# Weight-splitting low halves: computation moved from the Vector engine to GpSimd, with a constant scale tile and one new semaphore

A Trainium2 kernel in raw Bass, reviewed for correctness before it was run.

## The reference

~~~python
import numpy as np
import jax
import jax.numpy as jnp
def _softmax(x, axis=-1):
    return jax.nn.softmax(x, axis=axis)
def _gelu(x):
    return jax.nn.gelu(x, approximate=True)
def _silu(x):
    return jax.nn.silu(x)
def _sigmoid(x):
    return jax.nn.sigmoid(x)
def _layernorm(x, axis=-1, eps=1e-05):
    m = jnp.mean(x, axis=axis, keepdims=True)
    v = jnp.var(x, axis=axis, keepdims=True)
    return (x - m) / jnp.sqrt(v + eps)
def _scatter_add(tgt, idx, src, axis=0):
    return tgt.at[idx].add(src)
def _segment_sum(src, seg, n):
    return jax.ops.segment_sum(src, seg, n)
kernel_name = 'mk_cond_resid_d4_seqx_r4_6d897b'
def setup_inputs(seed: int=0):
    np.random.seed(seed)
    _w = jnp.asarray
    def _rec_inputs():
        import jax
        import jax.numpy as jnp
        _rk = jax.random.key(seed)
        x = 8.748e-05 + 1 * jax.random.normal(jax.random.fold_in(_rk, 1), (4, 512, 512), jnp.float32)
        _lenS = 512 - jax.random.randint(jax.random.fold_in(_rk, 7), (4,), 0, max(1, 512 // 4) + 1, jnp.int32)
        _lenS2 = 512 - jax.random.randint(jax.random.fold_in(_rk, 8), (4,), 0, max(1, 512 // 4) + 1, jnp.int32)
        fside_BxSx1_0 = -0.00499425 + 1.0058 * jax.random.normal(jax.random.fold_in(_rk, 11), (4, 512, 1), jnp.float32)
        cond_2048 = 0.00513981 + 1.0024 * jax.random.normal(jax.random.fold_in(_rk, 12), (4, 512), jnp.float32)
        return (x, fside_BxSx1_0, cond_2048)
    x, fside_BxSx1_0, cond_2048 = _rec_inputs()
    def _L0_cond_setup():
        import jax, jax.numpy as jnp
        import numpy as np
        G, N, K = (16, 512, 5120)
        key = jax.random.key(seed)
        k1, k2, k3 = jax.random.split(key, 3)
        return {'emb_s': jax.random.normal(k1, (G, N, 1), dtype=jnp.float32), 'emb_t': jax.random.normal(k2, (G, 1, N), dtype=jnp.float32), 'attention_weights': jax.random.normal(k3, (G, N, N), dtype=jnp.float32), 'k': K}
    _L0_cond_all = _L0_cond_setup()
    _L0_cond_in = {k: v for k, v in _L0_cond_all.items() if k in ()}
    del _L0_cond_all
    def _L1_cond_setup():
        import jax, jax.numpy as jnp
        import numpy as np
        HEADS = 16
        EPS = 1e-06
        def _rms_norm(x, g):
            xf = x.astype(jnp.float32)
            y = xf * jax.lax.rsqrt(jnp.mean(xf * xf, axis=-1, keepdims=True) + EPS)
            return y.astype(x.dtype) * g
        key = jax.random.key(seed)
        ks = jax.random.split(key, 6)
        b, n, dim, emb_dim = (4, 512, 512, 512)
        d_head = dim // HEADS
        return {'x': jax.random.normal(ks[0], (b, n, dim), jnp.float32), 'emb': jax.random.normal(ks[1], (b, 1, emb_dim), jnp.float32), 'W_emb': jax.random.normal(ks[2], (emb_dim, 2 * dim), jnp.float32) * emb_dim ** (-0.5), 'b_emb': jnp.zeros((2 * dim,), jnp.float32), 'g_norm': jnp.ones((dim,), jnp.float32), 'W_qkv': jax.random.normal(ks[3], (dim, 3 * dim), jnp.float32) * dim ** (-0.5), 'g_q': jnp.ones((d_head,), jnp.float32), 'g_k': jnp.ones((d_head,), jnp.float32), 'W_out': jax.random.normal(ks[4], (dim, dim), jnp.float32) * dim ** (-0.5)}
    _L1_cond_all = _L1_cond_setup()
    _L1_cond_in = {k: v for k, v in _L1_cond_all.items() if k in ('W_emb', 'b_emb', 'g_norm', 'W_qkv', 'g_q', 'g_k', 'W_out')}
    del _L1_cond_all
    def _L2_cond_setup():
        import jax, jax.numpy as jnp
        import numpy as np
        DT = 0.01
        EPSILON = 0.08
        ALPHA = 0.7
        BETA = 0.8
        CLAMP = 20.0
        B, T, N = (64, 128, 512)
        def _derivative(q, p, drive, coupling, bias):
            i_couple = jnp.tanh(q) @ coupling.T
            dq = q - q ** 3 / 3.0 - p + drive + i_couple + bias
            dp = EPSILON * (q + ALPHA - BETA * p)
            return (dq, dp)
        def _rk4_step(q, p, drive, coupling, bias):
            dq1, dp1 = _derivative(q, p, drive, coupling, bias)
            dq2, dp2 = _derivative(q + 0.5 * DT * dq1, p + 0.5 * DT * dp1, drive, coupling, bias)
            dq3, dp3 = _derivative(q + 0.5 * DT * dq2, p + 0.5 * DT * dp2, drive, coupling, bias)
            dq4, dp4 = _derivative(q + DT * dq3, p + DT * dp3, drive, coupling, bias)
            q_next = q + DT / 6.0 * (dq1 + 2 * dq2 + 2 * dq3 + dq4)
            p_next = p + DT / 6.0 * (dp1 + 2 * dp2 + 2 * dp3 + dp4)
            q_next = jnp.clip(q_next, -CLAMP, CLAMP)
            p_next = jnp.clip(p_next, -CLAMP, CLAMP)
            return (q_next, p_next)
        key = jax.random.key(seed)
        k1, k2, k3, k4 = jax.random.split(key, 4)
        return {'q0': jax.random.normal(k1, (B, N), dtype=jnp.float32), 'p0': jax.random.normal(k2, (B, N), dtype=jnp.float32), 'input_drive_seq': jax.random.normal(k3, (B, T, N), dtype=jnp.float32), 'coupling': jax.random.normal(k4, (N, N), dtype=jnp.float32) * 0.01, 'bias': jnp.zeros((N,), dtype=jnp.float32)}
    _L2_cond_all = _L2_cond_setup()
    _L2_cond_in = {k: v for k, v in _L2_cond_all.items() if k in ('coupling', 'bias')}
    del _L2_cond_all
    def _L3_cond_setup():
        import jax, jax.numpy as jnp
        import numpy as np
        B, T, D = (16, 128, 512)
        key = jax.random.key(seed)
        k0, k1, k2, k3 = jax.random.split(key, 4)
        scale = 1.0 / np.sqrt(D)
        return {'initial_state': jax.random.normal(k0, (B, D), jnp.float32), 'inputs': jax.random.normal(k1, (B, T, D), jnp.float32), 'W_ih': jax.random.normal(k2, (D, 3 * D), jnp.float32) * scale, 'W_hh': jax.random.normal(k3, (D, 3 * D), jnp.float32) * scale, 'b_ih': jnp.zeros((3 * D,), jnp.float32), 'b_hh': jnp.zeros((3 * D,), jnp.float32)}
    _L3_cond_all = _L3_cond_setup()
    _L3_cond_in = {k: v for k, v in _L3_cond_all.items() if k in ('W_ih', 'W_hh', 'b_ih', 'b_hh')}
    del _L3_cond_all
    return {'x': x, 'fside_BxSx1_0': fside_BxSx1_0, 'cond_2048': cond_2048, 'L1_cond_W_emb': _L1_cond_in['W_emb'], 'L1_cond_b_emb': _L1_cond_in['b_emb'], 'L1_cond_g_norm': _L1_cond_in['g_norm'], 'L1_cond_W_qkv': _L1_cond_in['W_qkv'], 'L1_cond_g_q': _L1_cond_in['g_q'], 'L1_cond_g_k': _L1_cond_in['g_k'], 'L1_cond_W_out': _L1_cond_in['W_out'], 'L2_cond_coupling': _L2_cond_in['coupling'], 'L2_cond_bias': _L2_cond_in['bias'], 'L3_cond_W_ih': _L3_cond_in['W_ih'], 'L3_cond_W_hh': _L3_cond_in['W_hh'], 'L3_cond_b_ih': _L3_cond_in['b_ih'], 'L3_cond_b_hh': _L3_cond_in['b_hh']}
def reference(x, fside_BxSx1_0, cond_2048, L1_cond_W_emb, L1_cond_b_emb, L1_cond_g_norm, L1_cond_W_qkv, L1_cond_g_q, L1_cond_g_k, L1_cond_W_out, L2_cond_coupling, L2_cond_bias, L3_cond_W_ih, L3_cond_W_hh, L3_cond_b_ih, L3_cond_b_hh):
    import jax
    import jax.numpy as jnp
    def _L0_cond_ref(emb_s, emb_t, attention_weights, k):
        import jax, jax.numpy as jnp
        import numpy as np
        G, N, K = (16, 512, 5120)
        g, n = (emb_s.shape[0], emb_s.shape[1])
        adj = emb_s * emb_t
        att = jax.nn.softmax(attention_weights, axis=-1) * (1.0 / np.sqrt(n).astype(np.float32))
        adj = adj * att
        diag = jnp.arange(n)
        adj = adj.at[:, diag, diag].set(-jnp.inf)
        flat = adj.reshape(g, n * n)
        _, idx = jax.lax.top_k(flat, k)
        rows = jnp.arange(g)[:, None]
        out = jnp.zeros((g, n * n), dtype=adj.dtype).at[rows, idx].set(1.0)
        return out.reshape(g, n, n)
    def _L1_cond_ref(x, emb, W_emb, b_emb, g_norm, W_qkv, g_q, g_k, W_out):
        import jax, jax.numpy as jnp
        import numpy as np
        HEADS = 16
        EPS = 1e-06
        def _rms_norm(x, g):
            xf = x.astype(jnp.float32)
            y = xf * jax.lax.rsqrt(jnp.mean(xf * xf, axis=-1, keepdims=True) + EPS)
            return y.astype(x.dtype) * g
        b, n, dim = x.shape
        h = HEADS
        d = dim // h
        scale_shift = emb @ W_emb + b_emb
        scale, shift = jnp.split(scale_shift, 2, axis=-1)
        xn = _rms_norm(x, g_norm) * (1.0 + scale) + shift
        qkv = xn @ W_qkv
        qkv = qkv.reshape(b, n, 3, h, d)
        q, k, v = jnp.moveaxis(qkv, 2, 0)
        q = jnp.swapaxes(q, 1, 2)
        k = jnp.swapaxes(k, 1, 2)
        v = jnp.swapaxes(v, 1, 2)
        q = _rms_norm(q, g_q)
        k = _rms_norm(k, g_k)
        logits = jnp.einsum('bhqd,bhkd->bhqk', q, k) * d ** (-0.5)
        attn = jax.nn.softmax(logits, axis=-1)
        o = jnp.einsum('bhqk,bhkd->bhqd', attn, v)
        o = jnp.swapaxes(o, 1, 2).reshape(b, n, dim)
        return o + o @ W_out
    def _L2_cond_ref(q0, p0, input_drive_seq, coupling, bias):
        import jax, jax.numpy as jnp
        import numpy as np
        DT = 0.01
        EPSILON = 0.08
        ALPHA = 0.7
        BETA = 0.8
        CLAMP = 20.0
        B, T, N = (64, 128, 512)
        def _derivative(q, p, drive, coupling, bias):
            i_couple = jnp.tanh(q) @ coupling.T
            dq = q - q ** 3 / 3.0 - p + drive + i_couple + bias
            dp = EPSILON * (q + ALPHA - BETA * p)
            return (dq, dp)
        def _rk4_step(q, p, drive, coupling, bias):
            dq1, dp1 = _derivative(q, p, drive, coupling, bias)
            dq2, dp2 = _derivative(q + 0.5 * DT * dq1, p + 0.5 * DT * dp1, drive, coupling, bias)
            dq3, dp3 = _derivative(q + 0.5 * DT * dq2, p + 0.5 * DT * dp2, drive, coupling, bias)
            dq4, dp4 = _derivative(q + DT * dq3, p + DT * dp3, drive, coupling, bias)
            q_next = q + DT / 6.0 * (dq1 + 2 * dq2 + 2 * dq3 + dq4)
            p_next = p + DT / 6.0 * (dp1 + 2 * dp2 + 2 * dp3 + dp4)
            q_next = jnp.clip(q_next, -CLAMP, CLAMP)
            p_next = jnp.clip(p_next, -CLAMP, CLAMP)
            return (q_next, p_next)
        drive_tbn = jnp.swapaxes(input_drive_seq, 0, 1)
        def scan_fn(carry, drive):
            q, p = carry
            q, p = _rk4_step(q, p, drive, coupling, bias)
            return ((q, p), q)
        (_, _), q_trace_tbn = jax.lax.scan(scan_fn, (q0, p0), drive_tbn)
        return jnp.swapaxes(q_trace_tbn, 0, 1)
    def _L3_cond_ref(initial_state, inputs, W_ih, W_hh, b_ih, b_hh):
        import jax, jax.numpy as jnp
        import numpy as np
        B, T, D = (16, 128, 512)
        def cell(h, x):
            gi = x @ W_ih + b_ih
            gh = h @ W_hh + b_hh
            i_r, i_z, i_n = jnp.split(gi, 3, axis=-1)
            h_r, h_z, h_n = jnp.split(gh, 3, axis=-1)
            r = jax.nn.sigmoid(i_r + h_r)
            z = jax.nn.sigmoid(i_z + h_z)
            n = jnp.tanh(i_n + r * h_n)
            h_new = (1.0 - z) * n + z * h
            return (h_new, h_new)
        xs = jnp.swapaxes(inputs, 0, 1)
        _, hs = jax.lax.scan(cell, initial_state, xs)
        return jnp.swapaxes(hs, 0, 1)
    x = x + _L0_cond_ref(fside_BxSx1_0, cond_2048[:, None, :], x, 5120)
    x = x + _L1_cond_ref(x, cond_2048[:, None, :], L1_cond_W_emb, L1_cond_b_emb, L1_cond_g_norm, L1_cond_W_qkv, L1_cond_g_q, L1_cond_g_k, L1_cond_W_out)
    x = x + _L2_cond_ref(cond_2048, cond_2048, x, L2_cond_coupling, L2_cond_bias)
    x = x + _L3_cond_ref(cond_2048, x, L3_cond_W_ih, L3_cond_W_hh, L3_cond_b_ih, L3_cond_b_hh)
    return x
_drawn_inputs = setup_inputs
def setup_inputs(seed=0):
    import zlib
    import numpy as np
    out = dict(_drawn_inputs(seed))
    spreads = {'L1_cond_b_emb': (0.0, 0.1),
     'L1_cond_g_norm': (1.0, 0.2),
     'L1_cond_g_q': (1.0, 0.6),
     'L1_cond_g_k': (1.0, 0.6),
     'L2_cond_bias': (0.0, 0.1),
     'L3_cond_b_ih': (0.0, 0.687),
     'L3_cond_b_hh': (0.0, 0.8)}
    factors = {}
    for name, (base, spread) in spreads.items():
        noise = np.random.default_rng([zlib.crc32(name.encode()), seed]).standard_normal(out[name].shape)
        drawn = base * np.exp(spread * noise) if base else spread * noise
        out[name] = jnp.asarray(drawn.astype(out[name].dtype))
    for name, factor in factors.items():
        out[name] = (out[name] * factor).astype(out[name].dtype)
    return out
~~~

## The kernel before

This version passed the check below.

Parts that the change does not touch are left out, as marked.

~~~python
from contextlib import ExitStack
import concourse.bass as bass
from concourse import mybir
F32 = mybir.dt.float32
F16 = mybir.dt.float16
BF16 = mybir.dt.bfloat16
I32 = mybir.dt.int32
ALU = mybir.AluOpType
ACT = mybir.ActivationFunctionType
AX_X = mybir.AxisListType.X
P = 128
NB, T, D = 4, 512, 512
KC = D // P
TC = T // P
NT = NB * TC
S16 = KC * NB
HEADS, DH = 16, 32
TOPK = 5120
DIAGONAL = -3.0e38
C_QKV, C_OUT, C_IH, C_HH, C_CPL, C_ALL = 0, 1536, 2048, 3584, 5120, 5632
W_PIECE = C_ALL // 4
DT, EPSILON, ALPHA, BETA, CLAMP = 0.01, 0.08, 0.7, 0.8, 20.0
C_STAGE = [0.5 * DT, 0.5 * DT, DT, DT / 6.0]
W_SCALE = 128.0
GB = 8
NG = T // GB
LAG = 2
GH_CUT = [0, 0, 32, 64, 96]
GI_CUT = [0, 0] + [min(96, 14 * k) for k in range(1, GB)]
CPL_EARLY = 16
PRE = 19
PRE_AT = [0, 5, 9, 13]
def mixed_scan_kernel(nc, x, side, condT, cond, W_emb, b_emb, g_norm, g_qk, W_all, bias_l2, b_gates, out, dbg=None):
    ctx = ExitStack()
    with ctx:
        def sb(name, shape, dt=F32):
            return ctx.enter_context(nc.sbuf_tensor(name, shape, dt))
        def sem(name):
            return ctx.enter_context(nc.semaphore(name))
        bank = [ctx.enter_context(nc.psum_tensor(f"bank{i}", [P, 512], F32)) for i in range(8)]
        R_X = sb("R_X", [P, 8192])
        R_A = sb("R_A", [P, 12288])
        R_B = sb("R_B", [P, 4096])
        R_T = sb("R_T", [P, (T + 1) * S16])
        R_H = sb("R_H", [P, 6144])
        W_Q = sb("W_Q", [P, 2, KC, 1536], F16)
        W_O = sb("W_O", [P, 2, KC, 512], F16)
        X = R_X[:, :].rearrange("p (b t d) -> p b t d", b=NB, t=TC)
        ADJ = R_A[:, 0:8192].rearrange("p (b t d) -> p b t d", b=NB, t=TC)
        ADJ_B = R_A[:, 0:8192].rearrange("p (b n) -> p b n", b=NB)
        TRUNC = R_A[:, 8192:12288].bitcast(BF16).rearrange("p (b n) -> p b n", b=NB)
        MASK = R_B[:, 0:2048].bitcast(F16).rearrange("p (u n) -> p u n", u=2)
        TB = R_B[:, 2048:4096].rearrange("p (b d) -> p b d", b=NB)
        STG = R_T[:, 0:2 * W_PIECE].rearrange("p (u n) -> p u n", u=2)
        HALF = R_T[:, 2 * W_PIECE:4 * W_PIECE].bitcast(F16).rearrange("p (u h n) -> p u h n", u=2, h=2)
        WE = R_H[:, 0:4096].rearrange("p (k n) -> p k n", k=KC)
        X1T = R_T[:, 0:T * 16].rearrange("p (t c b) -> p t c b", t=T, c=KC)
        X1F = R_T[:, 0:(T + 1) * 16].rearrange("p (t s) -> p t s", t=T + 1)
        W_HH = R_X[:, 0:6144].bitcast(F16).rearrange("p (h k n) -> p h k n", h=2, k=KC)
        W_CP = R_X[:, 6144:8192].bitcast(F16).rearrange("p (h k n) -> p h k n", h=2, k=KC)
        W_IH = R_A[:, 0:6144].bitcast(F16).rearrange("p (h k n) -> p h k n", h=2, k=KC)
        W16 = nc.dram_tensor("w16_scratch", (P, 2, KC, C_ALL), F16, kind="Internal").ap()
        QKD = nc.dram_tensor("qk_scratch", (8, 2, P, T), F16, kind="Internal").ap()
        W16F = W16.rearrange("p h k n -> p h (k n)")
        XN = R_H[:, 0:2048].bitcast(F16).rearrange("p (h k n) -> p h k n", h=2, k=KC)
        OTH = XN
        OT = R_H[:, 2048:4096].rearrange("p (c n) -> p c n", c=KC)
        XB = OT
        QKH = R_H[:, 4096:5120].bitcast(F16).rearrange("p (u h n) -> p u h n", u=2, h=2)
        xnf = R_H[:, 5120:6144].rearrange("p (u n) -> p u n", u=2)
        XH = R_B[:, 0:2048].rearrange("p (t d) -> p t d", t=TC)
        PT = R_B[:, :].rearrange("p (u k n) -> p u k n", u=2, k=KC)
        QS = R_A[:, 0:4096].bitcast(F16).rearrange("p (h n) -> p h n", h=HEADS)
        KS = R_A[:, 4096:8192].bitcast(F16).rearrange("p (h n) -> p h n", h=HEADS)
        V = R_A[:, 8192:12288].rearrange("p (t h e) -> p t h e", t=TC, h=HEADS)
        X1V = R_T[:, 0:T * S16].rearrange("p (t c b) -> p c b t", t=T, c=KC)
        sqf = sb("sqf", [P, 2, 512])
        sd = sb("sd", [P, 2, 512])
        qn = sb("qn", [P, 2, 512])
        identf = sb("identf", [P, P])
        blk32 = sb("blk32", [P, P])
        ident16 = sb("ident16", [P, P], F16)
        ones16 = sb("ones16", [P, 2 * KC * GB * NB], F16)
        M16 = sb("M16", [P, 2, TC, 32], F16)
        sideT = sb("sideT", [P, NT])
        bemb = sb("bemb", [P, 8])
        gn = sb("gn", [P, KC])
        gqk = sb("gqk", [P, 2])
        gqs = sb("gqs", [P, 2])
        mod_a = sb("mod_a", [P, KC, NB])
        mod_b = sb("mod_b", [P, KC, NB])
        nmx = sb("nmx", [P, NT])
        esum = sb("esum", [P, NT])
        rsum = sb("rsum", [P, NT])
        rsc = sb("rsc", [P, NT])
        bitf = sb("bitf", [P, 32])
        biti = sb("biti", [P, 32], I32)
        key = sb("key", [P, NB], I32)
        zero = sb("zero", [P, NB], I32)
        cand = sb("cand", [P, NB], I32)
        addb = sb("addb", [P, NB], I32)
        c16 = sb("c16", [P, NB], F16)
        ssx = sb("ssx", [P, NT])
        stdx = sb("stdx", [P, NT])
        rstd = sb("rstd", [P, NT])
        eps = sb("eps", [P, 1])
        candf = cand[:, :].bitcast(F32)
        sx = [sem(f"x_loaded_{b}") for b in range(NB)]
        s_par = sem("small_loaded")
        s_we = sem("w_emb_loaded")
        s_tb = sem("cond_loaded")
        s_const = sem("constants_ready")
        s_iota = sem("identity_steps")
        s_max = sem("score_max")
        s_exp = sem("score_exp")
        s_rs = sem("score_scales")
        s_adj = sem("scores_ready")
        s_diag = sem("diagonal_out")
        s_trunc = sem("scores_truncated")
        s_mask = sem("mask_ready")
        s_mused = sem("mask_counted")
        s_c16 = sem("counts_copied")
        s_tot = sem("totals_ready")
        s_add = sem("bit_decided")
        s_key = sem("key_ready")
        s_cand = sem("candidate_ready")
        s_bits = sem("bit_table")
        s_wld = [sem(f"piece_loaded_{u}") for u in range(2)]
        s_whi = sem("piece_hi")
        s_wlo = sem("piece_lo")
        s_wst = [sem(f"piece_stored_{u}") for u in range(2)]
        s_wq = sem("projection_weights")
        s_emb = sem("scale_shift_done")
        s_mod = sem("modulation")
        s_modt = sem("modulation_steps")
        s_x0 = sem("x0_ready")
        s_kv = sem("key_value_constants")
        s_xb = sem("x_rows_copied")
        s_ss = sem("row_squares")
        s_std = sem("row_std")
        s_rstd = sem("row_rstd")
        s_xhat = sem("x_hat")
        s_raw = sem("x_transposed")
        s_rawE = sem("x_transposed_out")
        s_xT = sem("x_hat_transposed")
        s_xnf = sem("x_normed")
        s_xnh = sem("x_normed_hi")
        s_xn = sem("x_normed_halves")
        s_qk = sem("qk_projected")
        s_sqf = sem("qk_squared")
        s_ssq = sem("qk_squares_summed")
        s_sd = sem("qk_std")
        s_rr = sem("qk_rstd")
        s_qn = sem("qk_normed")
        s_qh = sem("qk_hi")
        s_ql = sem("qk_lo")
        s_qks = [sem(f"qk_stacked_{c}") for c in range(8)]
        s_qst = [sem(f"qk_stored_{u}") for u in range(2)]
        s_v = sem("v_projected")
        s_ve = sem("v_ready")
        s_a = sem("logits_rows")
        s_mx = sem("row_max")
        s_mt = sem("max_transposed")
        s_mc = sem("max_stacked")
        s_st = sem("logits_columns")
        s_e = sem("attention_weights")
        s_av = sem("values_summed")
        s_oe = sem("values_sums_read")
        s_ri = sem("softmax_sums")
        s_ao = sem("attention_out")
        s_oh = sem("attention_hi")
        s_ol = sem("attention_lo")
# ... lines 173 to 178 left out
        BIASB = sb("BIASB", [P, 12, GB * NB])
        ones = sb("ones", [P, GB * NB])
        TT = sb("TT", [P, KC, 2, NB], F16)
        HH = sb("HH", [P, KC, 2, NB], F16)
# ... lines 183 to 217 left out
        Z = sb("Z", [P, 128])
        QP = bank[0][:, 0:S16]
# ... lines 220 to 222 left out
        CPL = bank[1][:, 0:32].rearrange("p (h j b) -> p h j b", h=2, j=KC)
        GHN = bank[2][:, 0:64].rearrange("p (h n b) -> p h n b", h=2, n=8)
        GHZ = bank[5][:, 0:32].rearrange("p (h n b) -> p h n b", h=2, n=4)
        GI = [bank[i][:, 0:256].rearrange("p (n h c) -> p n h c", n=4, h=2) for i in (3, 4, 6)]
# ... lines 227 to 269 left out
        GH_MM = [(half, k, wblk + j, slot + j)
                 for slot, wblk in ((0, 8), (4, 0), (8, 4)) for half in (1, 0) for j in range(4) for k in range(KC)]
        GI_MM = [(half, k, wblk + j) for wblk in (0, 4, 8) for j in range(4) for half in (1, 0) for k in range(KC)]
        def groups(eng, body):
            for g in range(4):
                body(g, True, g >= 1, g >= LAG, g > LAG)
            with eng.Fori(0, (NG - 4) // 2) as i:
                body(i * 2 + 4, True, True, True, True)
                body(i * 2 + 5, True, True, True, True)
            body(NG, False, True, True, True)
            body(NG + 1, False, False, True, True)
        SPLIT_MM = [(hw, hx, c) for hw, hx in ((0, 0), (0, 1), (1, 0)) for c in range(KC)]
        ST_BANK = [2, 3, 4]
        PROJ_BANK = [0, 1, 5, 2]
        PIECES = 4 * KC
        block = ctx.enter_context(nc.Block())
        @block.tensor
        def _(pe):
# ... lines 288 to 369 left out
            count(4, 0)
            with pe.Fori(0, 14) as i:
                count(i * 2 + 5, 1)
                count(i * 2 + 6, 0)
            count(33, 0, True)
            with pe.Fori(0, 16) as i:
                count(i * 2 + 34, 1)
                count(i * 2 + 35, 0)
            pe.wait_ge(s_wq, 32)
            pe.wait_ge(s_kv, 2)
            with pe.Fori(0, NB) as b:
                for src, first, ready, read, done in ((XH, 3, s_xhat, s_xnf, s_xT), (XB, 6, s_xb, s_rawE, s_raw)):
                    pe.wait_ge(ready, b * 4 + 4)
# ... lines 383 to 498 left out
        def _(act):
# ... lines 500 to 547 left out
            def weight_hi(i, u, first=False):
                act.wait_ge(s_wld[u], i * 16 + 16)
                if not first:
                    act.wait_ge(s_wst[u], i * 16)
                act.activation(HALF[:, u, 0, :], STG[:, u, :], ACT.Copy, scale=W_SCALE).then_inc(s_whi, 1)
            for e in range(2):
                copy_counts(e, e % 2)
            for u in range(2):
                weight_hi(0, u, True)
            for e in range(2, 5):
                copy_counts(e, e % 2)
            with act.Fori(0, 7) as i:
                copy_counts(i * 4 + 5, 1)
                copy_counts(i * 4 + 6, 0)
# ... lines 562 to 565 left out
            copy_counts(33, 0)
            with act.Fori(0, 16) as i:
                copy_counts(i * 2 + 34, 1)
                copy_counts(i * 2 + 35, 0)
# ... lines 570 to 578 left out
            act.wait_ge(s_rstd, 1)
            with act.Fori(0, NB) as b:
                for t in range(TC):
                    act.activation(XH[:, t, :], X[:, b, t, :], ACT.Copy,
# ... lines 583 to 589 left out
                for cc in range(10):
                    if cc < 8:
# ... lines 592 to 594 left out
                        act.activation(sqf[:, cc % 2, :], bank[PROJ_BANK[cc % 4]][:, :], ACT.Square,
                                       scale=1.0 / W_SCALE).then_inc(s_sqf, 1)
                    if 1 <= cc <= 8:
                        act.wait_ge(s_ssq, b * 8 + cc)
# ... lines 599 to 607 left out
                    if 4 <= cc < 8:
                        t = cc - 4
                        act.wait_ge(s_v, b * 4 + (t + 1))
                        act.activation(V[:, t, :, 0:DH], bank[3 + t % 2][:, :].rearrange("p (h d) -> p h d", h=HEADS),
                                       ACT.Copy, scale=1.0 / W_SCALE).then_inc(s_ve, 1)
                def attention_hi(c):
                    act.wait_ge(s_ao, b * 4 + (c + 1))
# ... lines 615 to 645 left out
        def _(v):
            def evacuate_gi(g, gate, first):
                src = GI[gate]
                v.wait_ge(s_gim, g * 3 - 2 + gate)
                if gate == 0 and not first:
                    v.wait_ge(s_gic, g - 1)
                v.scalar_tensor_tensor(out=gie[:, :, :], in0=src[:, :, 1, :], scalar=1.0 / W_SCALE,
                                       in1=BIASB[:, 4 * gate:4 * gate + 4, :], op0=ALU.mult, op1=ALU.add).then_inc(s_gie, 1)
                v.wait_ge(s_gie, g * 3 - 2 + gate)
                v.scalar_tensor_tensor(out=GIn[:, 4 * gate:4 * gate + 4, :], in0=src[:, :, 0, :], scalar=1.0 / W_SCALE,
                                       in1=gie[:, :, :], op0=ALU.mult, op1=ALU.add).then_inc(s_gin, 1)
            def tanh_low(count):
                v.wait_ge(s_tf, count)
                v.tensor_tensor(TT[:, :, 1, :], v4(tf[:, :]), TT[:, :, 0, :], ALU.subtract).then_inc(s_t2, 1)
            def gru_n(m, t):
                v.wait_ge(s_rn, m + 1)
# ... lines 662 to 678 left out
            def cubic(count, c, q_s):
                v.wait_ge(s_sq, count)
                return v.scalar_tensor_tensor(out=ncub[:, :], in0=sq[:, :], scalar=c, in1=q_s,
                                              op0=ALU.subtract, op1=ALU.mult)
            def gru_z_half(m, t):
                v.wait_ge(s_ghz, m + 1)
                v.scalar_tensor_tensor(out=v4(zg1[:, :]), in0=GHZ[:, 1], scalar=1.0 / W_SCALE,
                                       in1=GIc[:, 8:12, t * NB:(t + 1) * NB], op0=ALU.mult, op1=ALU.add).then_inc(s_zg1, 1)
            def gru_z(m):
                v.wait_ge(s_zg1, m + 1)
                v.scalar_tensor_tensor(out=v4(zg[:, :]), in0=GHZ[:, 0], scalar=1.0 / W_SCALE,
                                       in1=v4(zg1[:, :]), op0=ALU.mult, op1=ALU.add).then_inc(s_zg, 1)
            def scan_group(g, rk, gi, gru, tail):
                for k in range(GB):
# ... lines 693 to 701 left out
                    for s in range(4):
# ... lines 703 to 723 left out
                        if rk and s == 1:
                            v.tensor_tensor(e1[:, :], zz[1], zc[:, :], ALU.subtract)
                        if rk and s == 2:
                            v.scalar_tensor_tensor(out=e2[:, :], in0=zz[2], scalar=2.0, in1=e1[:, :],
# ... lines 728 to 736 left out
                        if gru and last:
# ... lines 738 to 740 left out
                            v.scalar_tensor_tensor(out=nr1[:, :].rearrange("p (n b) -> p n b", b=NB), in0=GHN[:, 1],
                                                   scalar=1.0 / W_SCALE, in1=GIc[:, 0:8, k * NB:(k + 1) * NB],
                                                   op0=ALU.mult, op1=ALU.add).then_inc(s_nr1, 1)
                        if rk:
# ... lines 745 to 752 left out
                        if gru and last:
                            v.wait_ge(s_nr1, m + 1)
                            v.scalar_tensor_tensor(out=nr[:, :].rearrange("p (n b) -> p n b", b=NB), in0=GHN[:, 0],
                                                   scalar=1.0 / W_SCALE, in1=nr1[:, :].rearrange("p (n b) -> p n b", b=NB),
                                                   op0=ALU.mult, op1=ALU.add).then_inc(s_nr, 1)
                        if after and first:
# ... lines 759 to 767 left out
                        if rk:
                            b_done = done(v.tensor_tensor(base[:, :], gq[:, :], ncub[:, :], ALU.subtract))
                        if after and first:
                            gru_z_half(m - 1, (k - 1) % GB)
# ... lines 772 to 780 left out
                        if rk:
                            v.wait_ge(s_cp, n * 4 + (s + 1))
                            v.wait_ge(s_pre, b_done)
                            u_done = done(v.scalar_tensor_tensor(out=v4(part[:, :]), in0=CPL[:, 1], scalar=c / W_SCALE,
                                                                 in1=v4(base[:, :]), op0=ALU.mult, op1=ALU.add))
                            v.wait_ge(s_pre, u_done)
                            v.scalar_tensor_tensor(out=v4(QP), in0=CPL[:, 0], scalar=c / W_SCALE,
                                                   in1=v4(part[:, :]), op0=ALU.mult, op1=ALU.add).then_inc(s_q, 1)
                            v.scalar_tensor_tensor(out=v4(qq[(s + 1) % 4]), in0=CPL[:, 0], scalar=c / W_SCALE,
                                                   in1=v4(part[:, :]), op0=ALU.mult, op1=ALU.add).then_inc(s_qs, 1)
                        if gru and s == 3:
# ... lines 792 to 807 left out
            for c in range(KC):
                v.tensor_scalar(mod_a[:, c, :], mod_a[:, c, :], gn[:, c:c + 1], None, ALU.mult)
            v.tensor_scalar(gqs[:, :], gqk[:, :], 1.0 / W_SCALE, None, ALU.mult)
            v.wait_ge(s_bits, 1)
            v.tensor_copy(biti[:, :], bitf[:, :])
            v.memset(zero[:, :], 0)
            v.memset(cand[:, :], 0).then_inc(s_cand, 1)
            def compare(e, pair):
                for j in range(2):
                    v.wait_ge(s_cand, 1)
                    if e:
                        v.wait_ge(s_mused, e * 2 + (j - 1))
                    b = 2 * pair + j
                    v.tensor_scalar(MASK[:, j, :], ADJ_B[:, b, :], candf[:, b:b + 1], None, ALU.is_ge).then_inc(s_mask, 1)
            v.wait_ge(s_diag, NT)
            compare(0, 0)
            compare(1, 1)
            for pair in range(2):
                two = slice(2 * pair, 2 * pair + 2)
                v.wait_ge(s_tot, pair + 1)
                v.tensor_scalar(key[:, two], bank[2 + pair][:, 0:2], TOPK - 0.5, -1.0, ALU.is_lt,
                                ALU.mult).then_inc(s_add, 1)
                v.wait_ge(s_add, pair + 1)
                v.scalar_tensor_tensor(out=cand[:, two], in0=zero[:, two], scalar=biti[:, 0:1], in1=key[:, two],
                                       op0=ALU.bitwise_or, op1=ALU.bitwise_xor).then_inc(s_cand, 1)
            def decide_bit(e, pair, d, bit):
                two = slice(2 * pair, 2 * pair + 2)
                if not (isinstance(d, int) and d < 4):
                    v.wait_ge(s_key, d - 3)
                v.wait_ge(s_tot, e + 1)
                v.tensor_scalar(addb[:, two], bank[2 + pair][:, 0:2], TOPK - 0.5, bitf[:, bass.ds(bit, 1)], ALU.is_ge,
                                ALU.mult).then_inc(s_add, 1)
                v.wait_ge(s_add, d + 1)
                v.scalar_tensor_tensor(out=cand[:, two], in0=addb[:, two], scalar=biti[:, bass.ds(bit + 1, 1)],
                                       in1=key[:, two], op0=ALU.bitwise_xor, op1=ALU.bitwise_xor).then_inc(s_cand, 1)
            def compare_next(e, pair, d, source, new_bit=True):
                two = slice(2 * pair, 2 * pair + 2)
                for j in range(2):
                    v.wait_ge(s_cand, d + 1)
                    v.wait_ge(s_mused, e * 2 + (j - 1))
                    v.tensor_scalar(MASK[:, j, :], source[:, 2 * pair + j, :], candf[:, 2 * pair + j:2 * pair + j + 1],
                                    None, ALU.is_ge).then_inc(s_mask, 1)
                    if j == 0 and new_bit:
                        v.tensor_tensor(key[:, two], key[:, two], addb[:, two], ALU.bitwise_xor).then_inc(s_key, 1)
            def weight_lo(i, u):
                v.wait_ge(s_whi, i * 2 + (u + 1))
                v.scalar_tensor_tensor(out=HALF[:, u, 1, :], in0=STG[:, u, :], scalar=W_SCALE, in1=HALF[:, u, 0, :],
                                       op0=ALU.mult, op1=ALU.subtract).then_inc(s_wlo, 1)
            v.wait_ge(s_trunc, NT)
            compare_next(2, 0, 2, TRUNC, False)
            compare_next(3, 1, 2, TRUNC, False)
            decide_bit(2, 0, 2, 0)
            compare_next(4, 0, 3, TRUNC)
            weight_lo(0, 0)
            weight_lo(0, 1)
            decide_bit(3, 1, 3, 0)
            with v.Fori(0, 7) as i:
                for r in range(2):
                    compare_next(i * 4 + (5 + 2 * r), 1, i * 4 + (4 + 2 * r), TRUNC)
                    decide_bit(i * 4 + (4 + 2 * r), 0, i * 4 + (4 + 2 * r), i * 2 + (1 + r))
                    compare_next(i * 4 + (6 + 2 * r), 0, i * 4 + (5 + 2 * r), TRUNC)
                    weight_lo(i + 1, r)
                    decide_bit(i * 4 + (5 + 2 * r), 1, i * 4 + (5 + 2 * r), i * 2 + (1 + r))
            compare_next(33, 0, 32, ADJ_B, False)
            with v.Fori(0, 16) as i:
                compare_next(i * 2 + 34, 1, i * 2 + 32, ADJ_B)
                decide_bit(i * 2 + 33, 0, i * 2 + 32, i + 15)
                compare_next(i * 2 + 35, 0, i * 2 + 33, ADJ_B)
                decide_bit(i * 2 + 34, 1, i * 2 + 33, i + 15)
            v.wait_ge(s_cand, 65)
            for b in range(NB):
                for t in range(TC):
                    v.scalar_tensor_tensor(out=X[:, b, t, :], in0=ADJ[:, b, t, :], scalar=candf[:, b:b + 1],
                                           in1=X[:, b, t, :], op0=ALU.is_ge, op1=ALU.add).then_inc(s_x0, 1)
            v.wait_ge(s_x0, NT)
            v.memset(eps[:, :], 1e-6).then_inc(s_ye, 4)
            v.wait_ge(s_std, 1)
            v.reciprocal(rstd[:, :], stdx[:, :]).then_inc(s_rstd, 1)
            with v.Fori(0, NB) as b:
                for t in range(TC):
                    v.tensor_copy(XB[:, t, :], X[:, b, t, :]).then_inc(s_xb, 1)
                for c in range(KC):
                    v.wait_ge(s_xT, b * 4 + (c + 1))
                    if c >= 2:
                        v.wait_ge(s_xn, b * 4 + (c - 1))
                    v.tensor_scalar(xnf[:, c % 2, :], bank[3 + c % 2][:, :], mod_a[:, c, bass.ds(b, 1)],
                                    mod_b[:, c, bass.ds(b, 1)], ALU.mult, ALU.add).then_inc(s_xnf, 1)
                for cc in range(8):
                    v.wait_ge(s_sd, b * 8 + (cc + 1))
                    v.reciprocal(sd[:, cc % 2, :], sd[:, cc % 2, :]).then_inc(s_rr, 1)
                    v.wait_ge(s_rr, b * 8 + (cc + 1))
                    if cc >= 2:
                        v.wait_ge(s_ql, b * 8 + (cc - 1))
                    v.scalar_tensor_tensor(out=qn[:, cc % 2, :], in0=bank[PROJ_BANK[cc % 4]][:, :],
                                           scalar=gqs[:, cc % 2:cc % 2 + 1], in1=sd[:, cc % 2, :],
                                           op0=ALU.mult, op1=ALU.mult).then_inc(s_qn, 1)
                def row_max(h, t):
                    if h >= 2 and t == 0:
                        v.wait_ge(s_mt, b * 16 + (h - 1))
                    v.wait_ge(s_a, b * 64 + (4 * h + t + 1))
                    v.reduce_max(M16[:, h % 2, t, 0:1], bank[t % 2][:, :], AX_X).then_inc(s_mx, 1)
                def invert_sums(c, t):
                    if t == 0:
                        v.wait_ge(s_oe, b * 16 + (4 * c + 4))
# ... lines 912 to 927 left out
                for n in range(KC + 1):
                    if n < KC:
                        v.wait_ge(s_y, b * 4 + (n + 1))
                        if n >= 2:
                            v.wait_ge(s_x1, b * 4 + (n - 1))
                        v.scalar_tensor_tensor(out=qn[:, n % 2, :], in0=bank[PROJ_BANK[n]][:, :], scalar=1.0 / W_SCALE,
                                               in1=OT[:, n, :], op0=ALU.mult, op1=ALU.add).then_inc(s_ye, 1)
                    if n:
# ... lines 936 to 959 left out
        def _(pool):
            def update_h(m):
                pool.wait_ge(s_n, m + 1)
                pool.tensor_tensor(hd[:, :], hst[:, :], ng[:, :], ALU.subtract).then_inc(s_hd, 1)
                pool.wait_ge(s_z, m + 1)
                pool.wait_ge(s_hd, m + 1)
# ... lines 966 to 976 left out
            def scan_group(g, rk, gi, gru, tail):
                for k in range(GB):
                    n = g * GB + k
                    m = n - LAG * GB
                    after = tail or (gru and k > 0)
                    static = isinstance(n, int)
                    if after:
                        update_h(m - 1)
                        pool.wait_ge(s_h1, m + 1)
                        pool.tensor_tensor(HH[:, :, 1, :], v4(hst[:, :]), HH[:, :, 0, :], ALU.subtract).then_inc(s_h2, 1)
                    x2 = (rk or (k == 0 and gi)) and not (static and n == 0)
                    t = (k - 1) % GB
                    if x2 and not (static and n == 1):
                        pool.wait_ge(s_xl, n - 1)
                    if x2 and k == 1 and not (static and g == 0):
                        pool.wait_ge(s_xg, g)
                    if rk or x2:
                        pool.wait_ge(s_clip, n + 1)
                    if rk:
                        sum_drive(n + 1, (k + 1) % 2)
                    if x2:
                        pool.tensor_tensor(x2f[:, :], X1F[:, n - 1], zc[:, 0:16], ALU.add).then_inc(s_xf, 1)
                        pool.tensor_tensor(XGn[:, :, 0, t, :], v4(X1F[:, n - 1]), v4(zc[:, 0:16]),
                                           ALU.add).then_inc(s_xh, 1)
                    if rk:
                        scale_drive(n + 1, (k + 1) % 2)
                    if x2:
                        pool.wait_ge(s_xf, n)
                        pool.wait_ge(s_xh, n)
                        pool.tensor_tensor(XGn[:, :, 1, t, :], v4(x2f[:, :]), XGn[:, :, 0, t, :],
                                           ALU.subtract).then_inc(s_xl, 1)
                        pool.tensor_tensor(X1F[:, n - 1], X1F[:, n - 1], zc[:, 0:16], ALU.add).then_inc(s_x2, 1)
                        if k == 0:
                            pool.wait_ge(s_xl, n)
                            if not (static and g == 1):
                                pool.wait_ge(s_gim, g * 3 - 3)
                            pool.tensor_tensor(XGc[:, :, :, :, :].rearrange("p c h t b -> p (c h t b)"),
                                               XGn[:, :, :, :, :].rearrange("p c h t b -> p (c h t b)"), ones16[:, :],
                                               ALU.mult).then_inc(s_xg, 1)
                    if after:
                        add_h(m - 1)
            for a in (identf, blk32):
                pool.memset(a[:, :], 0.0 if a is identf else 1.0)
            pool.memset(ones16[:, :], 1.0)
            pool.memset(M16[:, :, :, :], 0.0)
            for j in range(31):
                pool.memset(bitf[:, j:j + 1], float(2 ** (30 - j)))
            pool.memset(bitf[:, 31:32], 0.0).then_inc(s_bits, 1)
            pool.wait_ge(s_bits, 1)
            pool.affine_select(out=identf[:, :], in_=identf[:, :], compare_op=ALU.not_equal, fill=1.0, base=0,
                               pattern=[[-1, P]], channel_multiplier=1).then_inc(s_iota, 1)
            pool.affine_select(out=blk32[:, :], in_=blk32[:, :], compare_op=ALU.is_ge, fill=0.0, base=0,
                               pattern=[[-32, 4], [0, 32]], channel_multiplier=1).then_inc(s_iota, 1)
            pool.wait_ge(s_iota, 2)
            pool.affine_select(out=blk32[:, :], in_=blk32[:, :], compare_op=ALU.is_ge, fill=0.0, base=31,
                               pattern=[[32, 4], [0, 32]], channel_multiplier=-1)
            pool.tensor_copy(ident16[:, :], identf[:, :]).then_inc(s_const, 1)
            for i in range(NT):
                b, t = i // TC, i % TC
                pool.wait_ge(s_adj, i + 1)
                a = ADJ[:, b, t, t * P:(t + 1) * P]
                pool.affine_select(out=a, in_=a, compare_op=ALU.not_equal, fill=DIAGONAL, base=0,
                                   pattern=[[-1, P]], channel_multiplier=1).then_inc(s_diag, 1)
            pool.wait_ge(s_x0, NT)
            pool.memset(KS[96:128, :, :], -1.0).then_inc(s_kv, 1)
            pool.wait_ge(s_kv, 1)
            pool.memset(V[:, :, :, DH:2 * DH], 1.0).then_inc(s_kv, 1)
            with pool.Fori(0, NB) as b:
                for c in range(KC):
                    pool.wait_ge(s_xnh, b * 4 + (c + 1))
                    pool.tensor_tensor(XN[:, 1, c, :], xnf[:, c % 2, :], XN[:, 0, c, :], ALU.subtract).then_inc(s_xn, 1)
                for cc in range(8):
                    pool.wait_ge(s_qh, b * 8 + (cc + 1))
                    if cc >= 2:
                        pool.wait_ge(s_qst[cc % 2], b * 128 + (cc // 2) * 32)
                    pool.tensor_tensor(QKH[:, cc % 2, 1, :], qn[:, cc % 2, :], QKH[:, cc % 2, 0, :],
                                       ALU.subtract).then_inc(s_ql, 1)
                for c in range(KC):
                    pool.wait_ge(s_oh, b * 4 + (c + 1))
                    pool.tensor_tensor(OTH[:, 1, c, :], OT[:, c, :], OTH[:, 0, c, :], ALU.subtract).then_inc(s_ol, 1)
            pool.wait_ge(s_prep, 1)
            pool.wait_ge(s_x1, 16)
            if dbg is not None:
                pool.wait_ge(s_we, 32)
            pool.wait_ge(s_h1, 1)
            pool.tensor_tensor(HH[:, :, 1, :], v4(hst[:, :]), HH[:, :, 0, :], ALU.subtract).then_inc(s_h2, 1)
            pool.tensor_copy(hd[:, :], hst[:, :]).then_inc(s_h, 1)
            sum_drive(0, 0)
            scale_drive(0, 0)
            groups(pool, scan_group)
            update_h(T - 1)
            add_h(T - 1)
        @block.sync
        def _(sp):
            for b in range(NB):
                sp.dma_start(X[:, b], x[b].rearrange("(t p) d -> p t d", p=P)).then_inc(sx[b], 16)
                if b == 0:
                    sp.dma_start(sideT[:, :], side).then_inc(s_par, 16)
                    sp.dma_start(cT[:, :], condT).then_inc(s_par, 16)
                    sp.dma_start(bemb[:, :], b_emb).then_inc(s_par, 16)
                    sp.dma_start(gn[:, :], g_norm).then_inc(s_par, 16)
                    sp.dma_start(gqk[:, :], g_qk).then_inc(s_par, 16)
                    sp.dma_start(bl2[:, :], bias_l2).then_inc(s_par, 16)
                    sp.dma_start(bg24[:, :], b_gates).then_inc(s_par, 16)
                    sp.dma_start(TB, cond.partition_broadcast(P)).then_inc(s_tb, 16)
            sp.dma_start(WE, W_emb.rearrange("(k p) n -> p k n", p=P)).then_inc(s_we, 16)
            def load_piece(i, u):
                sp.dma_start(STG[:, u, :], W_all[:, bass.ds((i * 2 + u) * W_PIECE, W_PIECE)]).then_inc(s_wld[u], 16)
            def store_piece(i, u):
                sp.wait_ge(s_wlo, i * 2 + (u + 1))
                sp.dma_start(W16F[:, :, bass.ds((i * 2 + u) * W_PIECE, W_PIECE)], HALF[:, u]).then_inc(s_wst[u], 16)
            for u in range(2):
                load_piece(0, u)
            with sp.Fori(0, PIECES // 2 - 1) as i:
                for u in range(2):
                    store_piece(i, u)
                    load_piece(i + 1, u)
            for u in range(2):
                store_piece(PIECES // 2 - 1, u)
            for u in range(2):
                sp.wait_ge(s_wst[u], 16 * PIECES // 2)
            sp.dma_start(W_Q[:, :, :, :], W16[:, :, :, C_QKV:C_OUT]).then_inc(s_wq, 16)
            sp.dma_start(W_O[:, :, :, :], W16[:, :, :, C_OUT:C_IH]).then_inc(s_wq, 16)
            with sp.Fori(0, NB) as b:
                for cc in range(9):
                    if cc < 8:
# ... lines 1103 to 1117 left out
            if dbg is not None:
                sp.wait_ge(s_x1, 16)
                sp.dma_start(dbg, X1F[:, 0:T]).then_inc(s_we, 16)
                sp.wait_ge(s_we, 32)
            with sp.Fori(0, NG) as j:
                sp.wait_ge(s_o, j * GB + GB)
                sp.dma_start(out[:, bass.ds(j * GB, GB), :], X1F[:, bass.ds(j * GB, GB), :]).then_inc(s_out, 16)
            sp.wait_ge(s_out, 16 * NG)
_ORDER = ["x", "side", "condT", "cond", "W_emb", "b_emb", "g_norm", "g_qk", "W_all", "bias_l2", "b_gates"]
def kernel(x, fside_BxSx1_0, cond_2048, L1_cond_W_emb, L1_cond_b_emb, L1_cond_g_norm, L1_cond_W_qkv, L1_cond_g_q,
           L1_cond_g_k, L1_cond_W_out, L2_cond_coupling, L2_cond_bias, L3_cond_W_ih, L3_cond_W_hh, L3_cond_b_ih,
           L3_cond_b_hh):
    import numpy as np
    import concourse.bacc as bacc
    from concourse.bass_utils import run_bass_kernel_spmd
    def columns(a):
# ... lines 1134 to 1137 left out
    arrays = {
# ... lines 1139 to 1145 left out
        "g_qk": np.stack([np.tile(np.asarray(L1_cond_g_q), P // DH), np.tile(np.asarray(L1_cond_g_k), P // DH)], axis=1),
# ... lines 1147 to 1152 left out
    args = [nc.dram_tensor(f"in_{k}", arrays[k].shape, mybir.dt.from_np(arrays[k].dtype), kind="ExternalInput").ap()
            for k in _ORDER]
    out = nc.dram_tensor("out_x", (P, T, S16), F32, kind="ExternalOutput").ap()
# ... lines 1156 to 1160 left out
~~~

## The change

The weights are split into fp16 high and low halves, piece by piece, while the top-k bit search runs. The change takes the low-half step off the Vector engine, which carries that search, and gives it to GpSimd, which is idle after the diagonal fill. GpSimd multiplies the staged piece in place by a tile filled with 128 and then subtracts the high half. The scale tile sits in a part of `R_T` that the staging buffers leave free.

~~~diff
--- before.py
+++ after.py
@@ -52,8 +52,9 @@
         MASK = R_B[:, 0:2048].bitcast(F16).rearrange("p (u n) -> p u n", u=2)
         TB = R_B[:, 2048:4096].rearrange("p (b d) -> p b d", b=NB)
         STG = R_T[:, 0:2 * W_PIECE].rearrange("p (u n) -> p u n", u=2)
         HALF = R_T[:, 2 * W_PIECE:4 * W_PIECE].bitcast(F16).rearrange("p (u h n) -> p u h n", u=2, h=2)
+        W_SCALES = R_T[:, 4 * W_PIECE:5 * W_PIECE]
         WE = R_H[:, 0:4096].rearrange("p (k n) -> p k n", k=KC)
         X1T = R_T[:, 0:T * 16].rearrange("p (t c b) -> p t c b", t=T, c=KC)
         X1F = R_T[:, 0:(T + 1) * 16].rearrange("p (t s) -> p t s", t=T + 1)
         W_HH = R_X[:, 0:6144].bitcast(F16).rearrange("p (h k n) -> p h k n", h=2, k=KC)
@@ -126,8 +127,9 @@
         s_cand = sem("candidate_ready")
         s_bits = sem("bit_table")
         s_wld = [sem(f"piece_loaded_{u}") for u in range(2)]
         s_whi = sem("piece_hi")
+        s_wsc = sem("piece_scaled")
         s_wlo = sem("piece_lo")
         s_wst = [sem(f"piece_stored_{u}") for u in range(2)]
         s_wq = sem("projection_weights")
         s_emb = sem("scale_shift_done")
@@ -848,26 +850,19 @@
                     v.tensor_scalar(MASK[:, j, :], source[:, 2 * pair + j, :], candf[:, 2 * pair + j:2 * pair + j + 1],
                                     None, ALU.is_ge).then_inc(s_mask, 1)
                     if j == 0 and new_bit:
                         v.tensor_tensor(key[:, two], key[:, two], addb[:, two], ALU.bitwise_xor).then_inc(s_key, 1)
-            def weight_lo(i, u):
-                v.wait_ge(s_whi, i * 2 + (u + 1))
-                v.scalar_tensor_tensor(out=HALF[:, u, 1, :], in0=STG[:, u, :], scalar=W_SCALE, in1=HALF[:, u, 0, :],
-                                       op0=ALU.mult, op1=ALU.subtract).then_inc(s_wlo, 1)
             v.wait_ge(s_trunc, NT)
             compare_next(2, 0, 2, TRUNC, False)
             compare_next(3, 1, 2, TRUNC, False)
             decide_bit(2, 0, 2, 0)
             compare_next(4, 0, 3, TRUNC)
-            weight_lo(0, 0)
-            weight_lo(0, 1)
             decide_bit(3, 1, 3, 0)
             with v.Fori(0, 7) as i:
                 for r in range(2):
                     compare_next(i * 4 + (5 + 2 * r), 1, i * 4 + (4 + 2 * r), TRUNC)
                     decide_bit(i * 4 + (4 + 2 * r), 0, i * 4 + (4 + 2 * r), i * 2 + (1 + r))
                     compare_next(i * 4 + (6 + 2 * r), 0, i * 4 + (5 + 2 * r), TRUNC)
-                    weight_lo(i + 1, r)
                     decide_bit(i * 4 + (5 + 2 * r), 1, i * 4 + (5 + 2 * r), i * 2 + (1 + r))
             compare_next(33, 0, 32, ADJ_B, False)
             with v.Fori(0, 16) as i:
                 compare_next(i * 2 + 34, 1, i * 2 + 32, ADJ_B)
@@ -1017,8 +1012,9 @@
                         add_h(m - 1)
             for a in (identf, blk32):
                 pool.memset(a[:, :], 0.0 if a is identf else 1.0)
             pool.memset(ones16[:, :], 1.0)
+            pool.memset(W_SCALES, W_SCALE)
             pool.memset(M16[:, :, :, :], 0.0)
             for j in range(31):
                 pool.memset(bitf[:, j:j + 1], float(2 ** (30 - j)))
             pool.memset(bitf[:, 31:32], 0.0).then_inc(s_bits, 1)
@@ -1036,8 +1032,14 @@
                 pool.wait_ge(s_adj, i + 1)
                 a = ADJ[:, b, t, t * P:(t + 1) * P]
                 pool.affine_select(out=a, in_=a, compare_op=ALU.not_equal, fill=DIAGONAL, base=0,
                                    pattern=[[-1, P]], channel_multiplier=1).then_inc(s_diag, 1)
+            with pool.Fori(0, PIECES // 2) as i:
+                for u in range(2):
+                    pool.wait_ge(s_whi, i * 2 + (u + 1))
+                    pool.tensor_tensor(STG[:, u, :], STG[:, u, :], W_SCALES, ALU.mult).then_inc(s_wsc, 1)
+                    pool.wait_ge(s_wsc, i * 2 + (u + 1))
+                    pool.tensor_tensor(HALF[:, u, 1, :], STG[:, u, :], HALF[:, u, 0, :], ALU.subtract).then_inc(s_wlo, 1)
             pool.wait_ge(s_x0, NT)
             pool.memset(KS[96:128, :, :], -1.0).then_inc(s_kv, 1)
             pool.wait_ge(s_kv, 1)
             pool.memset(V[:, :, :, DH:2 * DH], 1.0).then_inc(s_kv, 1)
~~~

## The check

The check is the build for the chip, then a run in the instruction-level simulator with its race detector on. The run must end, and the outputs must be finite and agree with the reference within bounds. The ways it can end:

A. it passes
B. a data race: two accesses to the same memory (SBUF, PSUM or DRAM) that nothing orders, a PSUM bank conflict among them
C. a semaphore race: a wait that different increments can meet, or an increment or clear that is not ordered with a wait and can change what the wait sees
D. deadlock or hang: instructions wait on each other for ever, whether the build finds the cycle, the simulator stops, or the run times out
E. NaN or inf turns up in an output or on the way
F. wrong values: finite, but they differ from the reference by more than the check allows
G. a read of memory that was never written or still holds another tile's data, or an access out of bounds
H. the build refuses the kernel: no space, an operand or instruction that the hardware rules do not allow, or a check of the builder such as low-precision accumulation
I. the chip stops the program with an error

## The review, before the run

**Placement of `W_SCALES`.** `W_PIECE` is 5632/4 = 1408. `STG` covers floats 0 to 2816 of `R_T`, and `HALF` covers 2816 to 5632: 2·2·1408 fp16 values are 2816 floats. `W_SCALES` covers 5632 to 7040. `R_T` holds 513·16 = 8208 floats, so the tile fits and overlaps neither buffer. The other visible views of `R_T` are `X1T`, `X1F` and `X1V`, which belong to the later phase. A view or early scratch use in the omitted lines could still collide, but `X1F` already claims the whole region.

**Initialisation.** `pool.memset(W_SCALES, W_SCALE)` comes before the `bitf` memsets. The last of those carries `.then_inc(s_bits, 1)`, and the pool then runs `pool.wait_ge(s_bits, 1)`. The memsets of `identf` and `blk32` were already ordered the same way in the passing version. Each partition is written and read by the same core.

**In-place write to `STG`.** This hazard is new, because the old code only read the piece. The other reader is ACT in `weight_hi`, whose activation increments `s_whi`. The pool waits for `i * 2 + (u + 1)` before multiplying, so ACT has finished with the piece. The subtract waits on `s_wsc` with the same count, which closes the same-engine read-after-write.

**Reuse of `STG`.** SP issues `load_piece(i + 1, u)` after `store_piece(i, u)`, which waits `s_wlo >= i*2+u+1`. Only the subtract raises `s_wlo`, and it follows the multiply through `s_wsc`. The load therefore follows both pool accesses and ACT's read.

**Reuse of `HALF`.** ACT overwrites the high half after `s_wst[u] >= i*16`. The pool writes the low half only after that activation's `s_whi`, so the earlier store has finished reading both halves.

**Counts.** `PIECES` is 16. The pool loop makes 8 trips of two pieces, giving 16 increments each of `s_wsc` and `s_wlo`. The old code gave 2 + 7·2 = 16 on `s_wlo`. SP's last wait is 7·2+2 = 16. ACT must raise `s_whi` 16 times in order u = 0, 1; part of that loop is omitted, but it is unchanged and met the same thresholds before. Each of the three semaphores has one incrementing engine.

**Deadlock.** The pool enters the loop after all 16 `s_diag` increments, so the search can start. Inside the loop it needs only `s_whi` from another engine. ACT's later pieces need SP's loads, which need `s_wlo` from earlier trips, so there is no cycle. The `s_kv` memsets now come after the loop; PE waits for `s_kv` only after `s_wq`, which needs all the stores anyway.

**Lost ordering on the Vector engine.** The removed `s_whi` waits tied DVE to ACT. The search still uses `s_cand`, `s_mused`, `s_key`, `s_tot` and `s_trunc`, and none of these was raised by `weight_lo`.

**Later reuse of `R_T`.** The chain from the last pool reads runs through `s_wlo`, the stores, SP's waits for 128 on both `s_wst`, and `s_wq`, to PE's `pe.wait_ge(s_wq, 32)`. The layer-output writes come from PE results, so they follow the last read of `W_SCALES`.

**Legality and numerics.** All operands are in SBUF. The pool already does an fp32 minus fp16 to fp16 `tensor_tensor` for `XN`, and an in-place fp32 one on `X1F`. All operands are `[128, 1408]`. Multiplying by 128 is an exact power-of-two scaling, so the low half equals the old one. GpSimd is slower here, and the Trainium skill's GPSIMD page puts two-input elementwise work at about twice the DVE time. With 32 such operations this costs only time.

**Semaphore budget.** Names visible or implied come to under the 256 on the core, of which some are reserved, so one more should fit.

The place that deserves the least trust is the scale tile's stretch of `R_T`, because some uses of that region lie in omitted lines. Every visible use is ordered.

Chances: A 92%, B 3%, C 0.5%, D 1.5%, E 0.5%, F 1%, G 0.5%, H 0.5%, I 0.5%.

Forecast: A.

## The result

The version failed with a data race.

~~~text
RaceCondition: Serialization hazard (Pool instruction with Q7 core 6 writing SBUF partitions 96-111 then Pool instruction with Q7 core 0 writing SBUF partitions 96-111): the earlier instruction is Pool instruction #102 and engine Pool is only synchronized with Pool instructions through #101 when the current instruction issues; two Q7 cores both reading, or both writing, the same 16 SBUF partitions at the same time can corrupt data and hang the Pool engine (seen on trn2 hardware). Make the Pool engine wait for the earlier instruction's completion before it issues the current one.
Earlier instruction:
I-22311 :  PL TensorTensor wait:S[piece_scaled]>=R[Pool_tmp_22306] out=[dt.float16@R_T_set+9856:[[16416, 128], [1, 1408]]] in=[dt.float32@R_T_set+1408:[[8208, 128], [1, 1408]], dt.float16@R_T_set+8448:[[16416, 128], [1, 1408]]] op=AluOpType.subtract  update:S[piece_lo]++1
Current instruction:
I-22315 :  PL Memset wait:S[x0_ready]>=16 out=[dt.float16@R_A_set+2367488:[[24576, 32], [1, 8192]]] mode=Const constant=48128  update:S[key_value_constants]++1
~~~

## The repair

A later version passed the same check. Against the failing version:

~~~diff
--- before.py
+++ after.py
@@ -1033,18 +1033,19 @@
                 a = ADJ[:, b, t, t * P:(t + 1) * P]
                 pool.affine_select(out=a, in_=a, compare_op=ALU.not_equal, fill=DIAGONAL, base=0,
                                    pattern=[[-1, P]], channel_multiplier=1).then_inc(s_diag, 1)
             with pool.Fori(0, PIECES // 2) as i:
                 for u in range(2):
                     pool.wait_ge(s_whi, i * 2 + (u + 1))
                     pool.tensor_tensor(STG[:, u, :], STG[:, u, :], W_SCALES, ALU.mult).then_inc(s_wsc, 1)
                     pool.wait_ge(s_wsc, i * 2 + (u + 1))
                     pool.tensor_tensor(HALF[:, u, 1, :], STG[:, u, :], HALF[:, u, 0, :], ALU.subtract).then_inc(s_wlo, 1)
+            pool.wait_ge(s_wlo, PIECES)
             pool.wait_ge(s_x0, NT)
             pool.memset(KS[96:128, :, :], -1.0).then_inc(s_kv, 1)
             pool.wait_ge(s_kv, 1)
             pool.memset(V[:, :, :, DH:2 * DH], 1.0).then_inc(s_kv, 1)
             with pool.Fori(0, NB) as b:
                 for c in range(KC):
                     pool.wait_ge(s_xnh, b * 4 + (c + 1))
                     pool.tensor_tensor(XN[:, 1, c, :], xnf[:, c % 2, :], XN[:, 0, c, :], ALU.subtract).then_inc(s_xn, 1)
                 for cc in range(8):
~~~

## Why

The fault is a missing wait between two Pool instructions. They share no bytes, but they give the same SBUF partitions to different Q7 cores.

The earlier instruction is the subtract at the end of the new loop: `pool.tensor_tensor(HALF[:, u, 1, :], STG[:, u, :], HALF[:, u, 0, :], ALU.subtract).then_inc(s_wlo, 1)`. The output offset 9856 in the message is fp16 elements of `R_T`. `HALF` starts at 5632, and each `u` and each half takes 1408 steps in order, so 5632 + 3·1408 = 9856 is `HALF[:, 1, 1, :]`, the subtract for `u` = 1. It covers 128 partitions, and the message has core 6 writing 96 to 111.

The later instruction is `pool.memset(KS[96:128, :, :], -1.0)`, which writes 32 partitions of `R_A`. The message has core 0 writing partitions 96 to 111 there. By the message, then, this instruction, which starts at partition 96, gives its first 16 partitions to core 0. Core 0 may finish its share of the subtract and start the memset while core 6 is still writing 96 to 111.

The memset waits only on `s_x0`, as the message shows (`S[x0_ready]>=16`). Vector raises `s_x0` at the end of the bit search.

Before the change the last Pool work ahead of this memset was the diagonal fill, which raises `s_diag`. Vector ran `v.wait_ge(s_diag, NT)` before the search, so `s_x0` at 16 proved that every earlier Pool instruction had finished.

The change puts 32 Pool instructions after the fill, and Vector no longer takes part in the weight split. The increments of `s_wlo` go to SP's `store_piece`, which leads on to `s_wst` and `s_wq`. PE waits for `s_wq` only after its counting loops. ACT does wait for `s_wst` in `weight_hi`, and its counts feed the search, but its last such wait, at `i` = 7, needs just the stores of trips 0 to 6. Nothing shown that leads to `s_x0` follows the subtracts of trip 7.

Inside the loop, `pool.wait_ge(s_wsc, i * 2 + (u + 1))` makes Pool wait for each multiply before the subtract that follows. The subtract after the last multiply has no such wait. This fits "only synchronized with Pool instructions through #101" when the earlier instruction is #102: Pool had waited for the last multiply, so the subtract left open is the last one, in trip 7 with `u` = 1.

Earlier subtracts are covered. Each core takes its instructions in order on the same partitions, so completion of the last multiply implies theirs.

The repair is the single line `pool.wait_ge(s_wlo, PIECES)` between the loop and the `s_x0` wait. `PIECES` is 16, the loop raises `s_wlo` 16 times, and in the shown code nothing else raises it after the change. The wait therefore passes only when the last subtract has completed on all cores, before the memset issues. This adds the missing order itself, so it cures the fault. It cannot add a deadlock: the increments come from Pool instructions ahead of it, and those depend on ACT and SP, which do not wait for the `KS` memset to finish the split. The repair touches nothing else, and the repaired version passed the check.

The race detector objects to missing order, not to a measured collision. The evidence does not settle whether the two writes overlapped in time in this run.

## On a chip

It can do harm if the two instructions overlap in time: the tool message says that two Q7 cores both writing the same 16 partitions "can corrupt data and hang the Pool engine (seen on trn2 hardware)". The Trainium skill's page "GPSIMD Engine Reference" supports the basis, since it says that consecutive Pool instructions are no barrier between the cores. Whether this kernel would overlap them on a chip was not run; part of the search appears to stand between the split and `s_x0`, which may leave time for the subtract to finish but orders nothing.

## The review in hindsight

The forecast was A, with 3% on B. The sentence where the question was missed is under deadlock, and is right about deadlock itself: "The `s_kv` memsets now come after the loop; PE waits for `s_kv` only after `s_wq`, which needs all the stores anyway." It asks who reads the memsets' results, and never asks what orders them after the Pool subtract in front of them. Hazards were judged by shared bytes, and `R_T` and `R_A` share none.

The initialisation paragraph says "Each partition is written and read by the same core." That holds between full 128-partition instructions, but it was not checked at `KS[96:128, :, :]`, which starts at partition 96.

The code held a clue. `pool.wait_ge(s_kv, 1)` stands between the memset of `KS[96:128]` and the memset of `V`, although the two lie in separate parts of `R_A`. That wait has no reason in the data; it orders a 32-partition instruction before a full one. Seeing it raises the same question one instruction earlier, where `s_x0` had covered Pool only through `s_diag`. The section on lost ordering followed Vector's waits, but did not ask which older wait the new Pool work had slipped past.

## What to carry to other kernels

When work moves onto GpSimd, look at the next Pool instruction after it, and at any whose operand starts at another partition. Two Pool instructions with different start partitions can put different Q7 cores on the same 16 partitions; where both read or both write them, the later needs a wait for the earlier's completion or an explicit drain between them, even when no byte is shared. An old wait on another engine's semaphore covers only the Pool work whose completion that increment follows, directly or through other engines, so trace it again after inserting anything in between. A Pool wait with no visible data reason may be there for exactly this.
